# A change to a kernel

A Trainium2 kernel in raw Bass. Each change is traced through the code before it is run; then its result is given, and at the end why.

## The inputs

From the reference program:

~~~python
kernel_name = 'mk_xattn_seq_d2_seqx_r8_737aa5'
~~~

The reference program's inputs, by name, type and shape:

~~~text
x: float32 [16, 128, 256]
ctx_2048: float32 [16, 128, 256]
mask_Bx1xSxS2_ff0: float32 [16, 1, 128, 128]
L0_xattn_Wq: float32 [256, 256]
L0_xattn_bq: float32 [256]
L0_xattn_Wk: float32 [256, 64]
L0_xattn_bk: float32 [64]
L0_xattn_Wv: float32 [256, 64]
L0_xattn_bv: float32 [64]
L0_xattn_Wo: float32 [256, 256]
L0_xattn_bo: float32 [256]
L0_xattn_gamma: float32 [256]
L0_xattn_beta: float32 [256]
L1_xattn_Wq: float32 [256, 256]
L1_xattn_bq: float32 [256]
L1_xattn_Wk: float32 [256, 64]
L1_xattn_bk: float32 [64]
L1_xattn_Wv: float32 [256, 64]
L1_xattn_bv: float32 [64]
L1_xattn_Wo: float32 [256, 256]
L1_xattn_bo: float32 [256]
L1_xattn_gamma: float32 [256]
L1_xattn_beta: float32 [256]
~~~

## The kernel

This version passes the check below. Parts that the changes do not touch are left out, as marked.

~~~python
from contextlib import ExitStack
import concourse.bass as bass
import numpy as np
from concourse import mybir
F32 = mybir.dt.float32
BF16 = mybir.dt.bfloat16
I32 = mybir.dt.int32
ALU = mybir.AluOpType
ACT = mybir.ActivationFunctionType
AX = mybir.AxisListType
P = 128
LAYERS, BATCH, L, S, D = 2, 16, 128, 128, 256
HEADS, KV, HD = 32, 8, 8
GROUP = HEADS // KV
KT = D // P
UNITS = LAYERS * BATCH
PARTS = 3
TERM_ROWS = PARTS * HD * PARTS
MAX_ROW = TERM_ROWS
STACK_ROWS = MAX_ROW + PARTS
RING = 4
STRIPS, PAIR = 4, 2
STRIP = 32
V_COLS = PAIR * (STRIPS * STRIP + HD)
KVD = KV * HD
SCALE = float(HD) ** -0.5
EPS = 1e-6
TWO_ONES = float(np.array([0x3F803F80], np.uint32).view(np.float32)[0])
HALF = GROUP * L // 2
CONTEXT_LOADS = (((0, 1), None), ((1, 2), None), ((2, 5), None), ((5, 8), 0), ((8, 11), 1), ((11, 16), 3))
X_T_LOADS = (((0, 1), None), ((1, 2), None), ((2, 4), None), ((4, 8), 1), ((8, 12), 4), ((12, 16), 7))
X_LOADS = (((0, 2), 1), ((2, 5), 2), ((5, 8), 4), ((8, 12), 6), ((12, 16), 9))
ROWS_PHASE, W_O_PHASE, LATER_W_PHASE = 0, 2, 10
KV_PLAN = {0: ((2, 2, 2), (3, 4, 4), (4, 6, 6)), 1: ((5, 2, 2), (6, 4, 4), (7, 6, 6)),
           2: ((8, 2, 2), (9, 4, 4), (10, 6, 6))}
K_PLAN = {(t, slot): b for t, plan in KV_PLAN.items() for b, slot, _ in plan}
V_PLAN = {(t, slot): b for t, plan in KV_PLAN.items() for b, _, slot in plan}
for n, late in enumerate(range(11, BATCH)):
    K_PLAN[4 + 2 * n, 4] = late
    V_PLAN[5 + 2 * n, 4] = late
O_BANK_PHASES = 2
CLEARED = (0, 4, 8, 16)
LAST_PHASE = UNITS + 4
def live(u):
    return 0 <= u < UNITS
def first_layer(u):
    return 0 <= u < BATCH
def need(engine, sem, count):
    if count > 0:
        engine.wait_ge(sem, count)
def group_of(loads, b):
    return next(n for n, ((low, high), _) in enumerate(loads) if low <= b < high)
def q_reads(u):
    return max(4 * u - 2, 0)
def projected(plan, t, slot):
    return 2 + sum((at, s) < (t, slot) for at, s in plan)
def cross_attention(nc, x, x_t, c_t, mask, w_q, w_kv, w_o, b_q, b_k, b_v, rows, out):
    with ExitStack() as ctx:
        def sb(name, shape, dt):
            return ctx.enter_context(nc.sbuf_tensor(name, shape, dt))
        def sem(name):
            return ctx.enter_context(nc.semaphore(name))
        q_scratch = nc.dram_tensor("q_scratch", (UNITS, PARTS, P, KT * L), BF16).ap()
        k_scratch = nc.dram_tensor("k_scratch", (BATCH, LAYERS, HD, PARTS, KV * S), BF16).ap()
        x_sb = sb("x_sb", [P, BATCH, D], F32)
        xT_sb = sb("xT_sb", [P, BATCH, KT, L], F32)
        cT_sb = sb("cT_sb", [P, BATCH, KT, S], F32)
# ... lines 68 to 70 left out
        wo_sb = sb("wo_sb", [P, LAYERS, KT, D], F32)
        bq_sb = sb("bq_sb", [P, LAYERS, KT], F32)
        bq_scaled = sb("bq_scaled", [P, LAYERS, KT], F32)
        bk_sb = sb("bk_sb", [LAYERS * KVD, 1], F32)
        bv_sb = sb("bv_sb", [P, LAYERS, KVD], F32)
        rows_sb = sb("rows_sb", [P, LAYERS, 3, D], F32)
        identf = sb("identf", [P, P], F32)
        qT = sb("qT", [P, 2, KT * L], F32)
        kT = sb("kT", [P, 2, S], F32)
        q_rest = sb("q_rest", [P, KT * L], F32)
        k_rest = sb("k_rest", [P, S], F32)
        head_q_rest = sb("head_q_rest", [P, L], F32)
        head_k_rest = sb("head_k_rest", [P, S], F32)
        q_parts = sb("q_parts", [P, 2, PARTS, KT * L], BF16)
        k_parts = sb("k_parts", [P, 2, PARTS, S], BF16)
        q_stack = sb("q_stack", [P, RING, HEADS, L], BF16)
        k_stack = sb("k_stack", [P, RING, KV, S], BF16)
        row_max = sb("row_max", [P, 2, HEADS], F32)
# ... lines 89 to 91 left out
        v_ones = sb("v_ones", [P, LAYERS, BATCH, V_COLS], F32)
        probs = sb("probs", [P, 2, KV, GROUP * L], F32)
# ... lines 94 to 96 left out
        attnT = sb("attnT", [P, KT, L], F32)
# ... lines 98 to 110 left out
        def bank(name):
            return ctx.enter_context(nc.psum_tensor(name, [P, 512], F32))
        s_bank = [bank("s_bank0"), bank("s_bank1")]
        t_bank = [bank("t_bank0"), bank("t_bank1")]
        oT_bank = bank("oT_bank")
        o_bank = bank("o_bank")
        qk_bank = bank("qk_bank")
        misc_bank = bank("misc_bank")
        weights_loaded = sem("weights_loaded")
        kv_weights_loaded = sem("kv_weights_loaded")
        biases_loaded = sem("biases_loaded")
        bv_loaded = sem("bv_loaded")
        rows_loaded = sem("rows_loaded")
        wo_loaded = sem("wo_loaded")
# ... lines 125 to 131 left out
        v_padded = sem("v_padded")
        v_padded_later = sem("v_padded_later")
        bias_scaled = sem("bias_scaled")
# ... lines 135 to 141 left out
        k_read = sem("k_read")
        v_ready = sem("v_ready")
        head_q_split = sem("head_q_split")
        head_k_split = sem("head_k_split")
        q_split = sem("q_split")
        k_split = sem("k_split")
        q_stored = [sem("q_stored0"), sem("q_stored1")]
        k_stored = [sem("k_stored0"), sem("k_stored1")]
        q_loaded = sem("q_loaded")
        k_loaded = sem("k_loaded")
        scores_ready = sem("scores_ready")
# ... lines 153 to 158 left out
        exp_done = sem("exp_done")
        oT_ready = sem("oT_ready")
        oT_copied = sem("oT_copied")
# ... lines 162 to 165 left out
        attnT_copied = sem("attnT_copied")
        proj_ready = sem("proj_ready")
# ... lines 168 to 174 left out
        NORM_STEPS = 4
        SPLIT_STEPS = 3
        MAX_STEPS = 4
        def wait_k_split(engine, b):
            if b == 0:
                engine.wait_ge(head_k_split, SPLIT_STEPS)
            else:
                engine.wait_ge(k_split, SPLIT_STEPS * b)
        block = ctx.enter_context(nc.Block())
        @block.sync
        def _(sp):
            def load_context(n):
                (low, high), _ = CONTEXT_LOADS[n]
                sp.dma_start(cT_sb[:, low:high], c_t.rearrange("p (b k) l -> p b k l", b=BATCH)[:, low:high]
                             ).then_inc(context_loaded[n], 16)
            def load_x_t(n):
                (low, high), _ = X_T_LOADS[n]
                sp.dma_start(xT_sb[:, low:high], x_t.rearrange("p (b k) l -> p b k l", b=BATCH)[:, low:high]
                             ).then_inc(x_t_loaded[n], 16)
# ... lines 194 to 196 left out
            def store_q(u):
                if u == 0:
                    sp.wait_ge(head_q_split, 2 + SPLIT_STEPS)
                sp.wait_ge(q_split, SPLIT_STEPS * (u + 1))
                sp.dma_start(q_scratch[u].rearrange("a p n -> p a n"), q_parts[:, u % 2]).then_inc(q_stored[u % 2], 16)
            def store_k(b):
                wait_k_split(sp, b)
                for part in range(PARTS):
                    sp.dma_start(k_scratch[b, :, :, part].rearrange("a d (h s) -> (a d) h s", h=KV),
                                 k_parts[:, b % 2, part]).then_inc(k_stored[b % 2], 16)
            def load_q(u):
                need(sp, scoresT_ready, KV * (u - RING + 1))
                sp.wait_ge(q_stored[u % 2], 16 * (u // 2 + 1))
                need(sp, q_loaded, 16 * u)
                sp.dma_start(q_stack[0:TERM_ROWS, u % RING].rearrange("p h l -> p (h l)"),
                             q_scratch[u].rearrange("a (d h) n -> (a d) (h n)", d=HD).unsqueeze(1)
                             .broadcast_to([PARTS * HD, PARTS, HEADS * L])).then_inc(q_loaded, 16)
            def load_k(u):
                b, layer = u % BATCH, u // BATCH
                if layer == 0:
                    sp.wait_ge(k_stored[b % 2], 16 * PARTS * (b // 2 + 1))
                if u == 0:
                    sp.wait_ge(k_padded, 1)
                need(sp, k_loaded, 16 * u)
                sp.dma_start(k_stack[0:TERM_ROWS, u % RING].rearrange("p h s -> p (h s)"),
                             k_scratch[b, layer].rearrange("d a n -> (d a) n").partition_broadcast(PARTS)
                             ).then_inc(k_loaded, 16)
            def load_max(u):
                sp.wait_ge(max_split, MAX_STEPS * (u + 1))
                need(sp, max_loaded, 16 * u)
                sp.dma_start(q_stack[MAX_ROW:STACK_ROWS, u % RING],
                             max_parts[:, u % 2].rearrange("p (o l) -> p o l", o=1)).then_inc(max_loaded, 16)
            def head():
                sp.dma_start(wq_sb[:, 0], w_q[0].rearrange("(k p) n -> p k n", p=P)).then_inc(weights_loaded, 16)
                load_x_t(0)
                sp.dma_start(wkv_sb[:].rearrange("p k a n -> p k (a n)"),
                             w_kv.rearrange("(k p) n -> p k n", p=P)).then_inc(kv_weights_loaded, 16)
                load_context(0)
                load_x_t(1)
                load_context(1)
                store_q(0)
                store_k(0)
                load_q(0)
                load_k(0)
                load_context(2)
                load_x_t(2)
                store_q(1)
                store_k(1)
            def phase(t):
                if live(t + 1):
                    load_q(t + 1)
                    load_k(t + 1)
                u = t - 5
                if live(u) and not first_layer(u):
                    sp.wait_ge(affine_step, 2 * (u + 1))
                    sp.dma_start(out[u - BATCH], x_sb[:, u - BATCH]).then_inc(y_left, 16)
                if live(t - 1):
                    load_max(t - 1)
                for n, (_, at) in enumerate(CONTEXT_LOADS):
                    if at == t:
                        load_context(n)
                for n, (_, at) in enumerate(X_T_LOADS):
                    if at == t:
                        load_x_t(n)
                if t == ROWS_PHASE:
                    sp.dma_start(rows_sb[:].rearrange("p a r n -> p (a r n)"),
                                 rows.partition_broadcast(P)).then_inc(rows_loaded, 16)
                for n, (_, at) in enumerate(X_LOADS):
                    if at == t:
                        load_x(n)
                if t == W_O_PHASE:
                    sp.dma_start(wo_sb[:, 0], w_o[0].rearrange("(k p) n -> p k n", p=P)).then_inc(wo_loaded, 16)
                if t == LATER_W_PHASE:
                    sp.dma_start(wq_sb[:, 1], w_q[1].rearrange("(k p) n -> p k n", p=P)).then_inc(later_weights_loaded, 16)
                    sp.dma_start(wo_sb[:, 1], w_o[1].rearrange("(k p) n -> p k n", p=P)).then_inc(later_weights_loaded, 16)
                if live(t + 2):
                    store_q(t + 2)
                for slot in range(KV):
                    if (t, slot) in K_PLAN:
                        store_k(K_PLAN[t, slot])
            head()
            for t in range(LAST_PHASE + 1):
                phase(t)
            sp.wait_ge(y_left, 16 * BATCH)
            for n in range(2):
                sp.wait_ge(q_stored[n], 16 * UNITS // 2)
                sp.wait_ge(k_stored[n], 16 * PARTS * BATCH // 2)
        @block.gpsimd
        def _(pool):
            def split(f, rest, parts, step, done):
                need(pool, step, done)
                nc.gpsimd.tensor_tensor(rest, f, parts[0], ALU.subtract).then_inc(step, 1)
                nc.gpsimd.tensor_tensor(parts[1], f, parts[0], ALU.subtract).then_inc(step, 1)
                pool.wait_ge(step, done + 2)
                nc.gpsimd.tensor_tensor(parts[2], rest, parts[1], ALU.subtract).then_inc(step, 1)
            def split_q(u):
                pool.wait_ge(q_read, q_reads(u + 1))
                n = L if u == 0 else KT * L
                split(qT[:, u % 2, 0:n], q_rest[:, 0:n], [q_parts[:, u % 2, a, 0:n] for a in range(PARTS)],
                      q_split, SPLIT_STEPS * u)
            def split_k(b):
                pool.wait_ge(k_read, 2 * (b + 1))
                split(kT[:, b % 2], k_rest[:], [k_parts[:, b % 2, a] for a in range(PARTS)],
                      k_split, SPLIT_STEPS * (b - 1))
            def split_max(u):
                parts, done = max_parts[:, u % 2], MAX_STEPS * u
                pool.wait_ge(max_negated, u + 1)
                need(pool, max_loaded, 16 * (u - 1))
                nc.gpsimd.tensor_copy(parts, max_neg[:]).then_inc(max_split, 1)
# ... lines 306 to 327 left out
            def affine(u):
                layer, b = u // BATCH, u % BATCH
                pool.wait_ge(norm_step, NORM_STEPS * (u + 1))
                nc.gpsimd.tensor_tensor(scaled[:], normed[:], rows_sb[:, layer, 1], ALU.mult).then_inc(affine_step, 1)
                pool.wait_ge(affine_step, 2 * u + 1)
                pool.wait_ge(x_bo_ready, u + 1)
                nc.gpsimd.tensor_tensor(x_sb[:, b], scaled[:], rows_sb[:, layer, 2], ALU.add).then_inc(affine_step, 1)
            def clear_values(low, high, done):
                flat = v_ones[:, :, low:high]
                nc.gpsimd.memset(flat, 0.0).then_inc(v_padded_later, 1)
                pool.wait_ge(v_padded_later, done + 1)
                for layer in range(LAYERS):
                    for a in range(PAIR):
                        first = a * STRIPS * STRIP + PAIR * HD + a
                        nc.gpsimd.memset(v_ones[:, layer, low:high, first:first + 3 * STRIP + 1:STRIP], 1.0
                                         ).then_inc(v_padded_later, 1)
            def head():
                nc.gpsimd.memset(identf[:], 0.0).then_inc(ident_step, 1)
                nc.gpsimd.memset(minus_half[:], -0.5)
                pool.wait_ge(ident_step, 1)
                nc.gpsimd.affine_select(out=identf[:], in_=identf[:], compare_op=ALU.not_equal, fill=1.0, base=0,
                                        pattern=[[-1, P]], channel_multiplier=1).then_inc(ident_step, 1)
                split_q(0)
                clear_values(CLEARED[1], CLEARED[2], 0)
                pool.wait_ge(mask_step, 2)
                nc.gpsimd.partition_all_reduce(mask_any[:], mask_top[:], P, bass.bass_isa.ReduceOp.max
                                               ).then_inc(mask_reduced, 1)
                split_q(1)
                split_k(1)
                clear_values(CLEARED[2], CLEARED[3], 1 + LAYERS * PAIR)
            def phase(t):
                if live(t - 5):
                    affine(t - 5)
                if live(t - 1):
                    split_max(t - 1)
                if live(t - 4):
                    inverse_deviation(t - 4)
                if live(t - 3):
                    add_bias(t - 3)
                if live(t + 2):
                    split_q(t + 2)
                for slot in range(KV):
                    if (t, slot) in K_PLAN:
                        split_k(K_PLAN[t, slot])
# ... lines 372 to 375 left out
        def _(act):
            def exp(u, kv):
                act.wait_ge(scoresT_ready, KV * u + kv + 1)
                if kv == 0:
                    need(act, oT_ready, u - 1)
                nc.scalar.activation(probs[:, u % 2, kv], t_bank[kv % 2][:], ACT.Exp).then_inc(exp_done, 1)
            def read_q(u, k, bank):
                layer = u // BATCH
                act.wait_ge(q_projected, 1 if u == 0 else 2 * (u + 1))
                if k == 0 and u >= 2:
                    act.wait_ge(q_split, SPLIT_STEPS * (u - 1))
                    act.wait_ge(q_stored[u % 2], 16 * (u // 2))
                    if u == 2:
                        act.wait_ge(head_q_split, 2 + SPLIT_STEPS)
                for q in (qT[:, u % 2, k * L:(k + 1) * L], q_parts[:, u % 2, 0, k * L:(k + 1) * L]):
                    nc.scalar.activation(q, bank[:, k * L:(k + 1) * L], ACT.Identity,
                                         bias=bq_scaled[:, layer, k:k + 1], scale=SCALE).then_inc(q_read, 1)
            def read_k(b, source):
                act.wait_ge(k_projected, b + 1)
                if b >= 2:
                    wait_k_split(act, b - 2)
                    act.wait_ge(k_stored[b % 2], 16 * PARTS * (b // 2))
                for k in (kT[:, b % 2], k_parts[:, b % 2, 0]):
                    nc.scalar.activation(k, source[:, 0:S], ACT.Identity, bias=bk_sb[:, 0:1]).then_inc(k_read, 1)
            def copy_oT(u):
                act.wait_ge(oT_ready, u + 1)
                need(act, o_ready, u)
                nc.scalar.activation(oT_sb[:], oT_bank[:], ACT.Copy).then_inc(oT_copied, 1)
            def copy_attnT(u):
                act.wait_ge(attnT_ready, u + 1)
                need(act, proj_ready, u)
                nc.scalar.activation(attnT[:], o_bank[:, 0:D].rearrange("p (k l) -> p k l", k=KT),
                                     ACT.Copy).then_inc(attnT_copied, 1)
            def copy_yT(u):
                act.wait_ge(yT_ready, u + 1)
                nc.scalar.activation(xT_sb[:, u], qk_bank[:, 0:D].rearrange("p (k l) -> p k l", k=KT),
                                     ACT.Copy).then_inc(yT_copied, 1)
            def head():
                act.dma_start(bq_sb[:], b_q).then_inc(biases_loaded, 16)
                act.dma_start(bk_sb[:], b_k).then_inc(biases_loaded, 16)
                for n in range(2):
                    low, high = n * BATCH // 2, (n + 1) * BATCH // 2
                    act.dma_start(mask_sb[:, low:high], mask[low:high].rearrange("b o l s -> l (b o) s")
                                  ).then_inc(mask_loaded[n], 16)
                act.dma_start(bv_sb[:].rearrange("p a n -> p (a n)"), b_v.partition_broadcast(P)).then_inc(bv_loaded, 16)
                act.wait_ge(biases_loaded, 32)
                nc.scalar.activation(bq_scaled[:], bq_sb[:], ACT.Copy, scale=SCALE).then_inc(bias_scaled, 1)
                act.wait_ge(bias_scaled, 1)
                read_q(0, 0, t_bank[0])
                read_k(0, qk_bank)
                read_q(1, 0, o_bank)
                read_q(1, 1, o_bank)
                read_k(1, oT_bank)
            def phase(t):
                def slot(kv):
                    if live(t - 2):
                        exp(t - 2, kv)
                    if kv == 0 and first_layer(t - 5):
                        copy_yT(t - 5)
                    if kv == 2 and live(t - 3):
                        copy_oT(t - 3)
                    if kv in (3, 4) and live(t + 2):
                        read_q(t + 2, kv - 3, qk_bank)
                    if kv == 5 and live(t - 3):
                        copy_attnT(t - 3)
                    if (t, kv) in K_PLAN:
                        read_k(K_PLAN[t, kv], o_bank if t <= O_BANK_PHASES else misc_bank)
                for kv in range(KV):
                    slot(kv)
            head()
# ... lines 446 to 448 left out
        def _(dve):
            def maximum(u, kv):
                dve.wait_ge(scores_ready, KV * u + kv + 1)
                if kv == 0:
                    need(dve, maxT_ready, u - 1)
                nc.vector.tensor_reduce(row_max[:, u % 2, GROUP * kv:GROUP * (kv + 1)],
                                        s_bank[kv % 2][:].rearrange("p (g s) -> p g s", g=GROUP),
                                        AX.X, ALU.max).then_inc(max_done, 1)
            def negate_max(u):
                dve.wait_ge(maxT_ready, u + 1)
                need(dve, max_split, MAX_STEPS * u)
                nc.vector.tensor_scalar(max_neg[:], misc_bank[0:PARTS * HEADS, 0:L], -1.0, None,
                                        ALU.mult).then_inc(max_negated, 1)
            def normalise(u):
                o = o_bank[:].rearrange("p (n c) -> p n c", c=STRIP)
                dve.wait_ge(o_ready, u + 1)
                nc.vector.reciprocal(recip[:], o[:, :, PAIR * HD:PAIR * (HD + 1)]).then_inc(recip_done, 1)
                dve.wait_ge(recip_done, u + 1)
                need(dve, attnT_ready, u)
                nc.vector.tensor_tensor(attn[:].rearrange("p (n a d) -> p n a d", a=PAIR, d=HD),
                                        o[:, :, 0:PAIR * HD].rearrange("p n (a d) -> p n a d", a=PAIR),
                                        recip[:].unsqueeze(3).broadcast_to([P, 16, PAIR, HD]),
                                        ALU.mult).then_inc(o_normed, 1)
            def add_input(u):
                dve.wait_ge(proj_ready, u + 1)
                dve.wait_ge(x_bo_ready, u + 1)
                need(dve, norm_step, NORM_STEPS * u)
                nc.vector.tensor_tensor(z[:], o_bank[:, 0:D], x_bo[:, u % 2], ALU.add).then_inc(norm_step, 1)
            def moments(u):
                done = NORM_STEPS * u
                dve.wait_ge(norm_step, done + 1)
                nc.vector.bn_stats(stats[:], z[:]).then_inc(norm_step, 1)
                dve.wait_ge(norm_step, done + 2)
                nc.vector.bn_aggr(mean_var[:], stats[:]).then_inc(norm_step, 1)
            def standardise(u):
                dve.wait_ge(rstd_step, 2 * (u + 1))
                need(dve, affine_step, 2 * u - 1)
                nc.vector.tensor_scalar(normed[:], z[:], mean_var[:, 0:1], rstd[:, 0:1],
                                        ALU.subtract, ALU.mult).then_inc(norm_step, 1)
            def values(b, source):
                dve.wait_ge(v_projected, b + 1)
                if b == CLEARED[1]:
                    dve.wait_ge(v_padded_later, 1 + LAYERS * PAIR)
                if b == CLEARED[2]:
                    dve.wait_ge(v_padded_later, 2 * (1 + LAYERS * PAIR))
                for layer in range(LAYERS):
                    to = v_ones[:, layer, b].rearrange("p (a x) -> p a x", a=PAIR)[:, :, 0:STRIPS * STRIP]
                    nc.vector.tensor_tensor(
                        to.rearrange("p a (j c) -> p a j c", c=STRIP)[:, :, :, 0:HD],
                        source[:, layer * KVD:(layer + 1) * KVD].rearrange("p (a j d) -> p a j d", a=PAIR, d=HD),
                        bv_sb[:, layer].rearrange("p (a j d) -> p a j d", a=PAIR, d=HD),
                        ALU.add).then_inc(v_ready, 1)
            def clear_values():
                nc.vector.memset(v_ones[:, :, CLEARED[0]:CLEARED[1]], 0.0).then_inc(v_padded, 1)
                dve.wait_ge(v_padded, 1)
                for layer in range(LAYERS):
                    for a in range(PAIR):
                        first = a * STRIPS * STRIP + PAIR * HD + a
                        nc.vector.memset(v_ones[:, layer, CLEARED[0]:CLEARED[1], first:first + 3 * STRIP + 1:STRIP], 1.0
                                         ).then_inc(v_padded, 1)
# ... lines 509 to 522 left out
            def head_key():
                parts = [k_parts[:, 0, a] for a in range(PARTS)]
                dve.wait_ge(k_read, 2)
                nc.vector.tensor_tensor(head_k_rest[:], kT[:, 0], parts[0], ALU.subtract).then_inc(head_k_split, 1)
                nc.vector.tensor_tensor(parts[1], kT[:, 0], parts[0], ALU.subtract).then_inc(head_k_split, 1)
                dve.wait_ge(head_k_split, 2)
                nc.vector.tensor_tensor(parts[2], head_k_rest[:], parts[1], ALU.subtract).then_inc(head_k_split, 1)
            def head():
                nc.vector.memset(k_stack[64:96].rearrange("p r h l -> p (r h l)").bitcast(F32), TWO_ONES
                                 ).then_inc(k_padded, 1)
                clear_values()
                head_query()
                head_key()
                dve.wait_ge(bv_loaded, 16)
                dve.wait_ge(v_padded, 1 + LAYERS * PAIR)
                values(0, misc_bank)
                for n in range(2):
                    dve.wait_ge(mask_loaded[n], 16)
                    nc.vector.tensor_reduce(mask_top[:, n:n + 1], mask_sb[:, n * BATCH // 2:(n + 1) * BATCH // 2],
                                            AX.XY, ALU.max, apply_absolute_value=True).then_inc(mask_step, 1)
                values(1, s_bank[1])
                dve.wait_ge(mask_reduced, 1)
                nc.vector.tensor_tensor(mask_most[:], mask_any[:, 0:1], mask_any[:, 1:2], ALU.max).then_inc(mask_step, 1)
                dve.wait_ge(mask_step, 3)
                nc.vector.tensor_scalar(no_mask_flag[:], mask_most[:], 0.0, None, ALU.is_equal).then_inc(flag_ready, 1)
            def phase(t):
                def slot(kv):
                    if live(t):
                        maximum(t, kv)
                    if kv == 1 and live(t - 1):
                        negate_max(t - 1)
                    if kv == 2 and live(t - 4):
                        add_input(t - 4)
                    if kv == 3 and live(t - 4):
                        moments(t - 4)
                    if kv == 4 and live(t - 3):
                        normalise(t - 3)
                    if kv == 6 and live(t - 4):
                        standardise(t - 4)
                    if (t, kv - 1) in V_PLAN:
                        values(V_PLAN[t, kv - 1], misc_bank)
                for kv in range(KV):
                    slot(kv)
# ... lines 566 to 569 left out
        def _(pe):
            def scores(u, kv, masked):
                n, r = KV * u + kv, u % RING
                if kv == 0:
                    pe.wait_ge(q_loaded, 16 * (u + 1))
                    pe.wait_ge(k_loaded, 16 * (u + 1))
                if n == 1:
                    pe.wait_ge(v_ready, 2 * LAYERS)
                need(pe, max_done, n - 1)
                for g in range(GROUP):
# ... lines 580 to 607 left out
            def key(b, bank):
                for k in range(KT):
                    mm = nc.tensor.matmul(bank[:, 0:S], wkv_sb[:, k, 0], cT_sb[:, b, k],
                                          start=(k == 0), stop=(k == KT - 1))
                mm.then_inc(k_projected, 1)
# ... lines 613 to 617 left out
            def project_q(u, n):
                layer, b = u // BATCH, u % BATCH
                if n == 0:
                    if u > 2:
                        pe.wait_ge(q_read, q_reads(u))
                    need(pe, yT_copied, min(u - 6, BATCH))
                    if u == BATCH:
                        pe.wait_ge(later_weights_loaded, 32)
                    if layer == 0:
                        pe.wait_ge(x_t_loaded[group_of(X_T_LOADS, b)], 16)
                    else:
                        pe.wait_ge(yT_copied, b + 1)
                    if u == 2:
                        pe.wait_ge(k_read, 2)
                query(u, n, qk_bank, n == 0)
            def project_k(b, t):
# ... lines 634 to 637 left out
                    key(b, o_bank)
                else:
                    pe.wait_ge(max_negated, t)
                    pe.wait_ge(v_ready, LAYERS * projected(V_PLAN, t, 4))
                    key(b, misc_bank)
            def project_v(b, t, slot):
                need(pe, max_negated, t)
                if t > O_BANK_PHASES:
                    pe.wait_ge(k_read, 2 * projected(K_PLAN, t, slot))
                pe.wait_ge(v_ready, LAYERS * b)
                value(b, misc_bank)
            def transpose_max(u):
                pe.wait_ge(max_done, KV * (u + 1))
                need(pe, max_negated, u)
                pe.wait_ge(k_read, 2 * projected(K_PLAN, u + 1, 0))
                pe.wait_ge(v_ready, LAYERS * projected(V_PLAN, u + 1, 0))
                for a in range(PARTS):
                    mm = nc.tensor.matmul(misc_bank[a * HEADS:(a + 1) * HEADS, 0:L], row_max[:, u % 2], identf[:],
                                          start=True, stop=True)
                mm.then_inc(maxT_ready, 1)
            def probs_v(u, a, half):
                if half == 0:
                    pe.wait_ge(exp_done, KV * u + STRIPS * (a + 1))
                    if a == 0:
                        need(pe, oT_copied, u)
                        if u == 0:
                            pe.wait_ge(k_read, 4)
                        if first_layer(u):
                            pe.wait_ge(v_ready, LAYERS * (u + 1))
                columns = slice(half * HALF, (half + 1) * HALF)
                for j in range(STRIPS):
                    kv = a * STRIPS + j
                    mm = nc.tensor.matmul(oT_bank[STRIP * j:STRIP * (j + 1), columns],
                                          v_ones[:, u // BATCH, u % BATCH, kv * STRIP:(kv + 1) * STRIP],
                                          probs[:, u % 2, kv, columns], start=(a == 0 and half == 0), stop=(a == PAIR - 1),
                                          skip_group_check=True)
                if a == PAIR - 1 and half == 1:
                    mm.then_inc(oT_ready, 1)
            def transpose_o(u):
                pe.wait_ge(oT_copied, u + 1)
                need(pe, norm_step, NORM_STEPS * (u - 1) + 1)
                pe.wait_ge(k_read, 2 * projected(K_PLAN, O_BANK_PHASES + 1, 0))
                for g in range(GROUP):
                    mm = nc.tensor.transpose(o_bank[:, g * P:(g + 1) * P], oT_sb[:, g * L:(g + 1) * L], identf[:])
                mm.then_inc(o_ready, 1)
            def transpose_attn(u):
                pe.wait_ge(o_normed, u + 1)
                for k in range(KT):
                    mm = nc.tensor.transpose(o_bank[:, k * L:(k + 1) * L], attn[:, k * P:(k + 1) * P], identf[:])
                mm.then_inc(attnT_ready, 1)
            def project_out(u, k):
                if k == 0:
                    pe.wait_ge(attnT_copied, u + 1)
                    if u == 0:
                        pe.wait_ge(wo_loaded, 16)
                mm = nc.tensor.matmul(o_bank[:, 0:D], attnT[:, k], wo_sb[:, u // BATCH, k],
                                      start=(k == 0), stop=(k == KT - 1))
                if k == KT - 1:
                    mm.then_inc(proj_ready, 1)
            def transpose_y(u):
                pe.wait_ge(affine_step, 2 * (u + 1))
                pe.wait_ge(q_read, q_reads(u + 7))
                for k in range(KT):
                    mm = nc.tensor.transpose(qk_bank[:, k * L:(k + 1) * L], x_sb[:, u, k * P:(k + 1) * P], identf[:])
                mm.then_inc(yT_ready, 1)
            def head():
                pe.wait_ge(weights_loaded, 16)
                pe.wait_ge(x_t_loaded[0], 16)
                for n in range(KT):
                    query(0, n, t_bank[n], True)
                pe.wait_ge(kv_weights_loaded, 16)
                pe.wait_ge(context_loaded[0], 16)
                key(0, qk_bank)
                value(0, misc_bank)
                pe.wait_ge(x_t_loaded[1], 16)
                for n in range(KT):
                    query(1, n, o_bank, n == 0)
                pe.wait_ge(context_loaded[1], 16)
                key(1, oT_bank)
                value(1, s_bank[1])
            def phase(t, masked):
                def slot(kv):
                    if live(t):
                        scores(t, kv, masked)
                    if live(t - 2):
                        scoresT(t - 2, kv, masked)
                    if (t, kv) in K_PLAN:
                        project_k(K_PLAN[t, kv], t)
                    if (t, kv) in V_PLAN:
                        project_v(V_PLAN[t, kv], t, kv)
                slot(0)
                if live(t - 4):
                    project_out(t - 4, 1)
                if first_layer(t - 5):
                    transpose_y(t - 5)
                slot(1)
                if live(t - 1):
                    transpose_max(t - 1)
                if live(t - 3):
                    probs_v(t - 3, 1, 0)
                slot(2)
                if live(t - 3):
                    probs_v(t - 3, 1, 1)
                if live(t + 2):
                    project_q(t + 2, 0)
                slot(3)
                if live(t + 2):
                    project_q(t + 2, 1)
                if live(t - 3):
                    transpose_o(t - 3)
                slot(4)
                slot(5)
                if live(t - 3):
                    transpose_attn(t - 3)
                slot(6)
                if live(t - 2):
                    probs_v(t - 2, 0, 0)
                slot(7)
                if live(t - 2):
                    probs_v(t - 2, 0, 1)
                if live(t - 3):
                    project_out(t - 3, 0)
            head()
            pe.wait_ge(ident_step, 2)
            pe.wait_ge(flag_ready, 1)
# ... lines 763 to 769 left out
def kernel(**inputs):
    import concourse.bacc as bacc
    from concourse.bass_utils import run_bass_kernel_spmd
    def both(name):
        return [np.asarray(inputs[f"L{n}_xattn_{name}"]) for n in range(LAYERS)]
# ... lines 775 to 778 left out
    def features_first(a):
        return a.reshape(BATCH, L, KT, P).transpose(3, 0, 2, 1).reshape(P, BATCH * KT, L)
# ... lines 781 to 795 left out
    args = [nc.dram_tensor(name, a.shape, mybir.dt.from_np(a.dtype), kind="ExternalInput").ap()
            for name, a in arrays.items()]
    result = nc.dram_tensor("result", (BATCH, L, D), F32, kind="ExternalOutput").ap()
    cross_attention(nc, *args, result)
    done = run_bass_kernel_spmd(nc, [arrays], core_ids=[0])
    return done.results[0]["result"]
~~~

## The check

Each version is built for the chip and then run in the instruction-level simulator with its race detector on. The run must end, and the outputs must be finite and agree with the reference within bounds. A version can fail by a data race, a semaphore race, a deadlock, NaN or inf, wrong values, a read of memory that it has not written, or a refusal by the build. The simulator fills memory that was never written with NaN and refuses most reads of bytes that still belong to an earlier tile.

## Change 1, to the kernel above

~~~diff
--- before.py
+++ after.py
@@ -18,7 +18,8 @@
 TERM_ROWS = PARTS * HD * PARTS
 MAX_ROW = TERM_ROWS
 STACK_ROWS = MAX_ROW + PARTS
-RING = 4
+RING, KEY_RING, PARTS_RING = 4, 3, 8
+STORES = 4
 STRIPS, PAIR = 4, 2
 STRIP = 32
 V_COLS = PAIR * (STRIPS * STRIP + HD)
@@ -26,20 +27,21 @@
 SCALE = float(HD) ** -0.5
 EPS = 1e-6
 TWO_ONES = float(np.array([0x3F803F80], np.uint32).view(np.float32)[0])
-HALF = GROUP * L // 2
 CONTEXT_LOADS = (((0, 1), None), ((1, 2), None), ((2, 5), None), ((5, 8), 0), ((8, 11), 1), ((11, 16), 3))
 X_T_LOADS = (((0, 1), None), ((1, 2), None), ((2, 4), None), ((4, 8), 1), ((8, 12), 4), ((12, 16), 7))
 X_LOADS = (((0, 2), 1), ((2, 5), 2), ((5, 8), 4), ((8, 12), 6), ((12, 16), 9))
 ROWS_PHASE, W_O_PHASE, LATER_W_PHASE = 0, 2, 10
+K_SLOT, V_SLOT = 3, 5
 KV_PLAN = {0: ((2, 2, 2), (3, 4, 4), (4, 6, 6)), 1: ((5, 2, 2), (6, 4, 4), (7, 6, 6)),
            2: ((8, 2, 2), (9, 4, 4), (10, 6, 6))}
 K_PLAN = {(t, slot): b for t, plan in KV_PLAN.items() for b, slot, _ in plan}
 V_PLAN = {(t, slot): b for t, plan in KV_PLAN.items() for b, _, slot in plan}
 for n, late in enumerate(range(11, BATCH)):
-    K_PLAN[4 + 2 * n, 4] = late
-    V_PLAN[5 + 2 * n, 4] = late
+    K_PLAN[4 + 2 * n, K_SLOT] = late
+    V_PLAN[5 + 2 * n, V_SLOT] = late
 O_BANK_PHASES = 2
-CLEARED = (0, 4, 8, 16)
+CLEARED = (0, 4, 8, 12, 16)
+CLEAR_STEPS = 1 + LAYERS * PAIR
 LAST_PHASE = UNITS + 4
 def live(u):
     return 0 <= u < UNITS
@@ -61,7 +63,7 @@
         def sem(name):
             return ctx.enter_context(nc.semaphore(name))
         q_scratch = nc.dram_tensor("q_scratch", (UNITS, PARTS, P, KT * L), BF16).ap()
-        k_scratch = nc.dram_tensor("k_scratch", (BATCH, LAYERS, HD, PARTS, KV * S), BF16).ap()
+        k_scratch = nc.dram_tensor("k_scratch", (BATCH, PARTS, LAYERS, HD, KV * S), BF16).ap()
         x_sb = sb("x_sb", [P, BATCH, D], F32)
         xT_sb = sb("xT_sb", [P, BATCH, KT, L], F32)
         cT_sb = sb("cT_sb", [P, BATCH, KT, S], F32)
@@ -76,13 +78,13 @@
         rows_sb = sb("rows_sb", [P, LAYERS, 3, D], F32)
         identf = sb("identf", [P, P], F32)
         qT = sb("qT", [P, 2, KT * L], F32)
-        kT = sb("kT", [P, 2, S], F32)
+        kT = sb("kT", [P, KEY_RING, S], F32)
         q_rest = sb("q_rest", [P, KT * L], F32)
         k_rest = sb("k_rest", [P, S], F32)
         head_q_rest = sb("head_q_rest", [P, L], F32)
         head_k_rest = sb("head_k_rest", [P, S], F32)
         q_parts = sb("q_parts", [P, 2, PARTS, KT * L], BF16)
-        k_parts = sb("k_parts", [P, 2, PARTS, S], BF16)
+        k_parts = sb("k_parts", [P, PARTS_RING, PARTS, S], BF16)
         q_stack = sb("q_stack", [P, RING, HEADS, L], BF16)
         k_stack = sb("k_stack", [P, RING, KV, S], BF16)
         row_max = sb("row_max", [P, 2, HEADS], F32)
@@ -146,7 +148,7 @@
         q_split = sem("q_split")
         k_split = sem("k_split")
         q_stored = [sem("q_stored0"), sem("q_stored1")]
-        k_stored = [sem("k_stored0"), sem("k_stored1")]
+        k_stored = [sem(f"k_stored{n}") for n in range(STORES)]
         q_loaded = sem("q_loaded")
         k_loaded = sem("k_loaded")
         scores_ready = sem("scores_ready")
@@ -201,9 +203,9 @@
                 sp.dma_start(q_scratch[u].rearrange("a p n -> p a n"), q_parts[:, u % 2]).then_inc(q_stored[u % 2], 16)
             def store_k(b):
                 wait_k_split(sp, b)
-                for part in range(PARTS):
-                    sp.dma_start(k_scratch[b, :, :, part].rearrange("a d (h s) -> (a d) h s", h=KV),
-                                 k_parts[:, b % 2, part]).then_inc(k_stored[b % 2], 16)
+                need(sp, k_stored[b % STORES], 16 * (b // STORES))
+                sp.dma_start(k_scratch[b].rearrange("c a d (h s) -> (a d h) c s", h=KV), k_parts[:, b % PARTS_RING]
+                             ).then_inc(k_stored[b % STORES], 16)
             def load_q(u):
                 need(sp, scoresT_ready, KV * (u - RING + 1))
                 sp.wait_ge(q_stored[u % 2], 16 * (u // 2 + 1))
@@ -214,13 +216,13 @@
             def load_k(u):
                 b, layer = u % BATCH, u // BATCH
                 if layer == 0:
-                    sp.wait_ge(k_stored[b % 2], 16 * PARTS * (b // 2 + 1))
+                    sp.wait_ge(k_stored[b % STORES], 16 * (b // STORES + 1))
                 if u == 0:
                     sp.wait_ge(k_padded, 1)
-                need(sp, k_loaded, 16 * u)
-                sp.dma_start(k_stack[0:TERM_ROWS, u % RING].rearrange("p h s -> p (h s)"),
-                             k_scratch[b, layer].rearrange("d a n -> (d a) n").partition_broadcast(PARTS)
-                             ).then_inc(k_loaded, 16)
+                need(sp, k_loaded, 16 * PARTS * u)
+                for part in range(PARTS):
+                    sp.dma_start(k_stack[part * HD * PARTS:(part + 1) * HD * PARTS, u % RING].rearrange("p h s -> p (h s)"),
+                                 k_scratch[b, :, layer].rearrange("c d n -> d c n")).then_inc(k_loaded, 16)
             def load_max(u):
                 sp.wait_ge(max_split, MAX_STEPS * (u + 1))
                 need(sp, max_loaded, 16 * u)
@@ -234,6 +236,7 @@
                 load_context(0)
                 load_x_t(1)
                 load_context(1)
+                sp.dma_start(bv_sb[:].rearrange("p a n -> p (a n)"), b_v.partition_broadcast(P)).then_inc(bv_loaded, 16)
                 store_q(0)
                 store_k(0)
                 load_q(0)
@@ -278,9 +281,10 @@
             for t in range(LAST_PHASE + 1):
                 phase(t)
             sp.wait_ge(y_left, 16 * BATCH)
+            for n in range(STORES):
+                sp.wait_ge(k_stored[n], 16 * BATCH // STORES)
             for n in range(2):
                 sp.wait_ge(q_stored[n], 16 * UNITS // 2)
-                sp.wait_ge(k_stored[n], 16 * PARTS * BATCH // 2)
         @block.gpsimd
         def _(pool):
             def split(f, rest, parts, step, done):
@@ -296,7 +300,7 @@
                       q_split, SPLIT_STEPS * u)
             def split_k(b):
                 pool.wait_ge(k_read, 2 * (b + 1))
-                split(kT[:, b % 2], k_rest[:], [k_parts[:, b % 2, a] for a in range(PARTS)],
+                split(kT[:, b % KEY_RING], k_rest[:], [k_parts[:, b % PARTS_RING, a] for a in range(PARTS)],
                       k_split, SPLIT_STEPS * (b - 1))
             def split_max(u):
                 parts, done = max_parts[:, u % 2], MAX_STEPS * u
@@ -332,10 +336,10 @@
                 pool.wait_ge(affine_step, 2 * u + 1)
                 pool.wait_ge(x_bo_ready, u + 1)
                 nc.gpsimd.tensor_tensor(x_sb[:, b], scaled[:], rows_sb[:, layer, 2], ALU.add).then_inc(affine_step, 1)
-            def clear_values(low, high, done):
-                flat = v_ones[:, :, low:high]
-                nc.gpsimd.memset(flat, 0.0).then_inc(v_padded_later, 1)
-                pool.wait_ge(v_padded_later, done + 1)
+            def clear_values(n):
+                low, high = CLEARED[n + 1:n + 3]
+                nc.gpsimd.memset(v_ones[:, :, low:high], 0.0).then_inc(v_padded_later, 1)
+                pool.wait_ge(v_padded_later, n * CLEAR_STEPS + 1)
                 for layer in range(LAYERS):
                     for a in range(PAIR):
                         first = a * STRIPS * STRIP + PAIR * HD + a
@@ -347,14 +351,15 @@
                 pool.wait_ge(ident_step, 1)
                 nc.gpsimd.affine_select(out=identf[:], in_=identf[:], compare_op=ALU.not_equal, fill=1.0, base=0,
                                         pattern=[[-1, P]], channel_multiplier=1).then_inc(ident_step, 1)
+                clear_values(0)
+                clear_values(1)
                 split_q(0)
-                clear_values(CLEARED[1], CLEARED[2], 0)
                 pool.wait_ge(mask_step, 2)
                 nc.gpsimd.partition_all_reduce(mask_any[:], mask_top[:], P, bass.bass_isa.ReduceOp.max
                                                ).then_inc(mask_reduced, 1)
                 split_q(1)
                 split_k(1)
-                clear_values(CLEARED[2], CLEARED[3], 1 + LAYERS * PAIR)
+                clear_values(2)
             def phase(t):
                 if live(t - 5):
                     affine(t - 5)
@@ -392,10 +397,11 @@
                                          bias=bq_scaled[:, layer, k:k + 1], scale=SCALE).then_inc(q_read, 1)
             def read_k(b, source):
                 act.wait_ge(k_projected, b + 1)
-                if b >= 2:
-                    wait_k_split(act, b - 2)
-                    act.wait_ge(k_stored[b % 2], 16 * PARTS * (b // 2))
-                for k in (kT[:, b % 2], k_parts[:, b % 2, 0]):
+                if b >= KEY_RING:
+                    wait_k_split(act, b - KEY_RING)
+                if b >= PARTS_RING:
+                    act.wait_ge(k_stored[b % STORES], 16 * ((b - PARTS_RING) // STORES + 1))
+                for k in (kT[:, b % KEY_RING], k_parts[:, b % PARTS_RING, 0]):
                     nc.scalar.activation(k, source[:, 0:S], ACT.Identity, bias=bk_sb[:, 0:1]).then_inc(k_read, 1)
             def copy_oT(u):
                 act.wait_ge(oT_ready, u + 1)
@@ -413,13 +419,12 @@
             def head():
                 act.dma_start(bq_sb[:], b_q).then_inc(biases_loaded, 16)
                 act.dma_start(bk_sb[:], b_k).then_inc(biases_loaded, 16)
+                act.wait_ge(biases_loaded, 32)
+                nc.scalar.activation(bq_scaled[:], bq_sb[:], ACT.Copy, scale=SCALE).then_inc(bias_scaled, 1)
                 for n in range(2):
                     low, high = n * BATCH // 2, (n + 1) * BATCH // 2
                     act.dma_start(mask_sb[:, low:high], mask[low:high].rearrange("b o l s -> l (b o) s")
                                   ).then_inc(mask_loaded[n], 16)
-                act.dma_start(bv_sb[:].rearrange("p a n -> p (a n)"), b_v.partition_broadcast(P)).then_inc(bv_loaded, 16)
-                act.wait_ge(biases_loaded, 32)
-                nc.scalar.activation(bq_scaled[:], bq_sb[:], ACT.Copy, scale=SCALE).then_inc(bias_scaled, 1)
                 act.wait_ge(bias_scaled, 1)
                 read_q(0, 0, t_bank[0])
                 read_k(0, qk_bank)
@@ -430,16 +435,19 @@
                 def slot(kv):
                     if live(t - 2):
                         exp(t - 2, kv)
-                    if kv == 0 and first_layer(t - 5):
+                    if kv == 1 and first_layer(t - 5):
                         copy_yT(t - 5)
                     if kv == 2 and live(t - 3):
                         copy_oT(t - 3)
-                    if kv in (3, 4) and live(t + 2):
-                        read_q(t + 2, kv - 3, qk_bank)
-                    if kv == 5 and live(t - 3):
+                    if kv in (4, 5) and live(t + 2):
+                        read_q(t + 2, kv - 4, qk_bank)
+                    if kv == 6 and live(t - 3):
                         copy_attnT(t - 3)
-                    if (t, kv) in K_PLAN:
-                        read_k(K_PLAN[t, kv], o_bank if t <= O_BANK_PHASES else misc_bank)
+                    if t <= O_BANK_PHASES:
+                        if (t, kv) in K_PLAN:
+                            read_k(K_PLAN[t, kv], o_bank)
+                    elif kv == KV - 1 and (t, K_SLOT) in K_PLAN:
+                        read_k(K_PLAN[t, K_SLOT], misc_bank)
                 for kv in range(KV):
                     slot(kv)
             head()
@@ -487,10 +495,9 @@
                                         ALU.subtract, ALU.mult).then_inc(norm_step, 1)
             def values(b, source):
                 dve.wait_ge(v_projected, b + 1)
-                if b == CLEARED[1]:
-                    dve.wait_ge(v_padded_later, 1 + LAYERS * PAIR)
-                if b == CLEARED[2]:
-                    dve.wait_ge(v_padded_later, 2 * (1 + LAYERS * PAIR))
+                for n in range(3):
+                    if b == CLEARED[n + 1]:
+                        dve.wait_ge(v_padded_later, (n + 1) * CLEAR_STEPS)
                 for layer in range(LAYERS):
                     to = v_ones[:, layer, b].rearrange("p (a x) -> p a x", a=PAIR)[:, :, 0:STRIPS * STRIP]
                     nc.vector.tensor_tensor(
@@ -534,7 +541,7 @@
                 head_query()
                 head_key()
                 dve.wait_ge(bv_loaded, 16)
-                dve.wait_ge(v_padded, 1 + LAYERS * PAIR)
+                dve.wait_ge(v_padded, CLEAR_STEPS)
                 values(0, misc_bank)
                 for n in range(2):
                     dve.wait_ge(mask_loaded[n], 16)
@@ -547,16 +554,16 @@
                 nc.vector.tensor_scalar(no_mask_flag[:], mask_most[:], 0.0, None, ALU.is_equal).then_inc(flag_ready, 1)
             def phase(t):
                 def slot(kv):
+                    if kv == 5 and live(t - 3):
+                        normalise(t - 3)
                     if live(t):
                         maximum(t, kv)
                     if kv == 1 and live(t - 1):
                         negate_max(t - 1)
+                    if kv == 1 and live(t - 4):
+                        add_input(t - 4)
                     if kv == 2 and live(t - 4):
-                        add_input(t - 4)
-                    if kv == 3 and live(t - 4):
                         moments(t - 4)
-                    if kv == 4 and live(t - 3):
-                        normalise(t - 3)
                     if kv == 6 and live(t - 4):
                         standardise(t - 4)
                     if (t, kv - 1) in V_PLAN:
@@ -572,7 +579,7 @@
                 n, r = KV * u + kv, u % RING
                 if kv == 0:
                     pe.wait_ge(q_loaded, 16 * (u + 1))
-                    pe.wait_ge(k_loaded, 16 * (u + 1))
+                    pe.wait_ge(k_loaded, 16 * PARTS * (u + 1))
                 if n == 1:
                     pe.wait_ge(v_ready, 2 * LAYERS)
                 need(pe, max_done, n - 1)
@@ -638,7 +645,7 @@
                     key(b, o_bank)
                 else:
                     pe.wait_ge(max_negated, t)
-                    pe.wait_ge(v_ready, LAYERS * projected(V_PLAN, t, 4))
+                    pe.wait_ge(v_ready, LAYERS * projected(V_PLAN, t, K_SLOT))
                     key(b, misc_bank)
             def project_v(b, t, slot):
                 need(pe, max_negated, t)
@@ -655,23 +662,20 @@
                     mm = nc.tensor.matmul(misc_bank[a * HEADS:(a + 1) * HEADS, 0:L], row_max[:, u % 2], identf[:],
                                           start=True, stop=True)
                 mm.then_inc(maxT_ready, 1)
-            def probs_v(u, a, half):
-                if half == 0:
-                    pe.wait_ge(exp_done, KV * u + STRIPS * (a + 1))
-                    if a == 0:
-                        need(pe, oT_copied, u)
-                        if u == 0:
-                            pe.wait_ge(k_read, 4)
-                        if first_layer(u):
-                            pe.wait_ge(v_ready, LAYERS * (u + 1))
-                columns = slice(half * HALF, (half + 1) * HALF)
+            def probs_v(u, a):
+                pe.wait_ge(exp_done, KV * u + STRIPS * (a + 1))
+                if a == 0:
+                    need(pe, oT_copied, u)
+                    if u == 0:
+                        pe.wait_ge(k_read, 4)
+                    if first_layer(u):
+                        pe.wait_ge(v_ready, LAYERS * (u + 1))
                 for j in range(STRIPS):
                     kv = a * STRIPS + j
-                    mm = nc.tensor.matmul(oT_bank[STRIP * j:STRIP * (j + 1), columns],
+                    mm = nc.tensor.matmul(oT_bank[STRIP * j:STRIP * (j + 1)],
                                           v_ones[:, u // BATCH, u % BATCH, kv * STRIP:(kv + 1) * STRIP],
-                                          probs[:, u % 2, kv, columns], start=(a == 0 and half == 0), stop=(a == PAIR - 1),
-                                          skip_group_check=True)
-                if a == PAIR - 1 and half == 1:
+                                          probs[:, u % 2, kv], start=(a == 0), stop=(a == PAIR - 1))
+                if a == PAIR - 1:
                     mm.then_inc(oT_ready, 1)
             def transpose_o(u):
                 pe.wait_ge(oT_copied, u + 1)
@@ -685,15 +689,14 @@
                 for k in range(KT):
                     mm = nc.tensor.transpose(o_bank[:, k * L:(k + 1) * L], attn[:, k * P:(k + 1) * P], identf[:])
                 mm.then_inc(attnT_ready, 1)
-            def project_out(u, k):
-                if k == 0:
-                    pe.wait_ge(attnT_copied, u + 1)
-                    if u == 0:
-                        pe.wait_ge(wo_loaded, 16)
-                mm = nc.tensor.matmul(o_bank[:, 0:D], attnT[:, k], wo_sb[:, u // BATCH, k],
-                                      start=(k == 0), stop=(k == KT - 1))
-                if k == KT - 1:
-                    mm.then_inc(proj_ready, 1)
+            def project_out(u):
+                pe.wait_ge(attnT_copied, u + 1)
+                if u == 0:
+                    pe.wait_ge(wo_loaded, 16)
+                for k in range(KT):
+                    mm = nc.tensor.matmul(o_bank[:, 0:D], attnT[:, k], wo_sb[:, u // BATCH, k],
+                                          start=(k == 0), stop=(k == KT - 1))
+                mm.then_inc(proj_ready, 1)
             def transpose_y(u):
                 pe.wait_ge(affine_step, 2 * (u + 1))
                 pe.wait_ge(q_read, q_reads(u + 7))
@@ -726,37 +729,31 @@
                     if (t, kv) in V_PLAN:
                         project_v(V_PLAN[t, kv], t, kv)
                 slot(0)
-                if live(t - 4):
-                    project_out(t - 4, 1)
                 if first_layer(t - 5):
                     transpose_y(t - 5)
+                if live(t - 4):
+                    project_out(t - 4)
                 slot(1)
                 if live(t - 1):
                     transpose_max(t - 1)
                 if live(t - 3):
-                    probs_v(t - 3, 1, 0)
+                    probs_v(t - 3, 1)
                 slot(2)
-                if live(t - 3):
-                    probs_v(t - 3, 1, 1)
                 if live(t + 2):
                     project_q(t + 2, 0)
                 slot(3)
                 if live(t + 2):
                     project_q(t + 2, 1)
+                slot(4)
                 if live(t - 3):
                     transpose_o(t - 3)
-                slot(4)
                 slot(5)
+                slot(6)
+                if live(t - 2):
+                    probs_v(t - 2, 0)
                 if live(t - 3):
                     transpose_attn(t - 3)
-                slot(6)
-                if live(t - 2):
-                    probs_v(t - 2, 0, 0)
                 slot(7)
-                if live(t - 2):
-                    probs_v(t - 2, 0, 1)
-                if live(t - 3):
-                    project_out(t - 3, 0)
             head()
             pe.wait_ge(ident_step, 2)
             pe.wait_ge(flag_ready, 1)
~~~

### Trace

1. The hunks, in order.
   - Constants: `KEY_RING` 3, `PARTS_RING` 8, `STORES` 4, `K_SLOT` 3, `V_SLOT` 5, a five-entry `CLEARED`, `CLEAR_STEPS` 5. `HALF` goes.
   - Buffers: `k_scratch` reordered, `kT` 3 slots, `k_parts` 8 slots, four `k_stored` semaphores.
   - SP: one store per key, three loads per unit on `k_loaded`, `bv_sb` load, end waits.
   - Pool: `split_k` indices, three `clear_values` ranges, two before `split_q(0)`.
   - ACT: `read_k` guards, head order, slots of `copy_yT`, `read_q`, `copy_attnT` and late `read_k`.
   - DVE: clear waits, `normalise` before `maximum(t,5)`, `add_input` at 1, `moments` at 2.
   - PE: `k_loaded` count, undivided `probs_v` and `project_out`, new order in the phase.

2. Space. Growth is 6144-1536=4608 bytes for `k_parts` and 512 for `kT`. Printed buffers in bytes, the small `bq_sb`, `bq_scaled` and `bk_sb` apart: x, xT, cT 49152; wo 4096; bv 512; rows 6144; identf 512; qT 2048; kT 1536; q_rest 1024; three key or head rests 1536; q_parts 3072; k_parts 6144; q_stack 32768; k_stack 8192; row_max 256; v_ones 34816; probs 32768; attnT 1024. That is 185600. From their uses, the hidden ones come to about wq 4096, wkv 2048, mask 8192, x_bo 2048, oT_sb 2048, attn, z, normed, scaled 4096, max buffers about 1536, plus small ones: about 24.1 thousand. The total is near 209.7 thousand against about 208 KiB usable (the Trainium skill's SBUF page). It fits, with a margin that depends on hidden declarations.

3. Key store. The destination `c a d (h s) -> (a d h) c s` has strides a=8192, d=1024, h=128 elements, so the three merge into 128 rows of step 128. The shape [128,3,128] equals `k_parts[:, b % 8]`. Partition order (a,d,h) is the one the old store used.

4. Key load. `k_scratch[b, :, layer]` is [3,8,1024], viewed as [8,3,1024]; it fills 24 rows of 1024 in order d*3+c. The old image was `(d a)` repeated three times, so rows 0-23, 24-47 and 48-71 hold the same content as before. Element counts agree at 24576. The SBUF side steps partitions only in dim 0.

5. Can two loads confuse `k_loaded`? For u=0 three DMAs give 48. Load 1 waits `16 * PARTS * 1`=48; load 31 waits 1488. `scores(u)` waits 48(u+1), which needs all three loads. Partial sums never matter, because the next triple starts only at the full count. Slot reuse: `load_q(u)` waits `scoresT_ready` 8(u-3) on SP ahead of `load_k(u)`; for u=4 that is 8, unit 0 finished. Layer 1 loads follow the layer 0 wait for the same b on SP.

6. `k_stored`: store b waits 16*(b//4), so each semaphore has one store in flight. `load_k(0)` waits 16 on n=0, `load_k(15)` waits 64 on n=3, and the end waits 64 each. `read_k(8)` overwrites slot 0 after `k_stored[0]`>=16 (store 0); `read_k(12)` waits 32, store 4; `read_k(15)` waits 32 on n=3, store 7. Pool writes parts 1 and 2 only after that `k_read`, so the order is inherited.

7. `kT` slots: `read_k(3)` waits `head_k_split` 3; `read_k(4)` waits `k_split` 3; `read_k(15)` waits 36, split 12. Does phase 0 stall? ACT slot 6 needs `split_k(1)`, issued in the Pool head. Phase 1 slot 2 needs split 2, which Pool reaches after `split_q(2)`, fed by ACT slots 4 and 5 of phase 0. No cycle forms there.

8. Clears: ranges (4,8), (8,12), (12,16), with first-memset waits 1, 6, 11. The DVE waits are 5, 10, 15 at b=4, 8, 12. Range (0,4) is cleared by DVE, so all 16 are covered and values(12) cannot precede its clear. The earlier Pool position depends only on `ident_step`.

9. Head moves: `bv_loaded` receives 16 from SP before SP waits for any split, and DVE waits 16. ACT waits for `biases_loaded` 32 before issuing the mask loads; DVE needs the masks only after `values(0)`, and ACT's wait depends on its own two DMAs alone.

10. `qk_bank` in phase t: `transpose_y(t-5)` waits `q_read` 4(t+2)-2, meaning units through t+1 are read. ACT copies it at slot 1; `project_q(t+2,0)` waits `yT_copied` t-4, that very copy. For t=5: `transpose_y(0)` waits 26, and the copy gives 1, `need` is 1. The exp ahead of the copy needs PE slot 1, which sits before `project_q`. Acyclic.

11. `o_bank` in phase t: `project_out(t-4)` waits `attnT_copied` t-3, copied at slot 6 of phase t-1. DVE `add_input(t-4)` waits `proj_ready`. `transpose_o(t-3)` waits `norm_step` 4(t-4)+1, that add. `normalise` waits `o_ready`, `transpose_attn` waits `o_normed`, `copy_attnT` waits `attnT_ready`, and the next `project_out` waits that copy. Each engine change on the bank has a wait. At t=3, `transpose_o(0)` also waits `k_read` 22, all o_bank keys.

12. Could `normalise` before `maximum(t,5)` lock? PE slots up to 4 need `max_done` 8t+3, satisfied by maximum(t,2). After `transpose_o`, slot 5 needs 8t+4 and slot 6 needs 8t+5, maximum(t,4). `transpose_attn` needs only `normalise`; slot 7 needs maximum(t,5), which follows it. ACT slot 6 waits for `transpose_attn`, preceded on PE by `probs_v(t-2,0)`, needing exp up to kv 3 only. It advances.

13. `misc_bank`: key 11 at (4,3) waits `max_negated` 4 and `v_ready` 22. ACT reads at slot 7. Phase 5 `transpose_max(4)` waits `k_read` 24; value 11 at (5,5) waits 24 and `max_negated` 5; DVE reads it at kv 6; phase 6 `transpose_max(5)` waits `v_ready` 24. Last: key 15 at phase 12, value 15 at phase 13, the same pattern. Pool `split_k` and SP `store_k` wait for slot 7 at the end of their phase and are needed by nothing earlier.

14. `oT_bank`: four strips at partitions 0, 32, 64, 96, each with start at a=0 and stop at a=1 over 512 columns. By the Trainium skill's PSUM page the zero region is bank × quadrant, so no strip clears another, and 512 fp32 is one bank. Without halves there is no second group in a quadrant, so dropping `skip_group_check` leaves one ordinary group each. a=0 of u waits `oT_copied` u; a=1 waits `exp_done` 8u+8; `v_ready` covers first-layer units.

15. `z`: `add_input(u)` keeps `norm_step` 4u, and `moments` follows at kv 2. `x_bo` for t-4 comes from the previous Pool phase; add_bias and inverse_deviation are partly hidden, with counts unchanged. project_k's o_bank lines, scores, scoresT, split_max, value, query, head_query, load_x and kernel are also partly hidden; no verdict rests on them.

16. Weighing: no printed chain breaks. The riskiest new access is ACT's write to the reused `k_parts` slot while a store may read it, closed by `act.wait_ge(k_stored[b % STORES], 16 * ((b - PARTS_RING) // STORES + 1))`. The residual risks are SBUF space and hidden waits. The forecast is a pass.

Verdict before the run: it passes the check (chance of passing: 86 in 100).

### Result

The version passed the check.

## Why change 1 passed

A near version failed with a semaphore race:

~~~text
SemaphoreRace: SP (I-99) waits for semaphore $146 k_stored0 >= 32, which can be met by SP (I-90) (incremented it to 32) and also by SP (I-94) (incremented it to 48): on hardware the wait may pass after either.
~~~

From that version to this one:

~~~diff
--- before.py
+++ after.py
@@ -20,4 +20,5 @@
 STACK_ROWS = MAX_ROW + PARTS
 RING, KEY_RING, PARTS_RING = 4, 3, 8
+STORES = 4
 STRIPS, PAIR = 4, 2
 STRIP = 32
@@ -148,5 +149,5 @@
         k_split = sem("k_split")
         q_stored = [sem("q_stored0"), sem("q_stored1")]
-        k_stored = [sem("k_stored0"), sem("k_stored1")]
+        k_stored = [sem(f"k_stored{n}") for n in range(STORES)]
         q_loaded = sem("q_loaded")
         k_loaded = sem("k_loaded")
@@ -203,6 +204,7 @@
             def store_k(b):
                 wait_k_split(sp, b)
+                need(sp, k_stored[b % STORES], 16 * (b // STORES))
                 sp.dma_start(k_scratch[b].rearrange("c a d (h s) -> (a d h) c s", h=KV), k_parts[:, b % PARTS_RING]
-                             ).then_inc(k_stored[b % 2], 16)
+                             ).then_inc(k_stored[b % STORES], 16)
             def load_q(u):
                 need(sp, scoresT_ready, KV * (u - RING + 1))
@@ -215,5 +217,5 @@
                 b, layer = u % BATCH, u // BATCH
                 if layer == 0:
-                    sp.wait_ge(k_stored[b % 2], 16 * (b // 2 + 1))
+                    sp.wait_ge(k_stored[b % STORES], 16 * (b // STORES + 1))
                 if u == 0:
                     sp.wait_ge(k_padded, 1)
@@ -280,7 +282,8 @@
                 phase(t)
             sp.wait_ge(y_left, 16 * BATCH)
+            for n in range(STORES):
+                sp.wait_ge(k_stored[n], 16 * BATCH // STORES)
             for n in range(2):
                 sp.wait_ge(q_stored[n], 16 * UNITS // 2)
-                sp.wait_ge(k_stored[n], 16 * BATCH // 2)
         @block.gpsimd
         def _(pool):
@@ -398,5 +401,5 @@
                     wait_k_split(act, b - KEY_RING)
                 if b >= PARTS_RING:
-                    act.wait_ge(k_stored[b % 2], 16 * ((b - PARTS_RING) // 2 + 1))
+                    act.wait_ge(k_stored[b % STORES], 16 * ((b - PARTS_RING) // STORES + 1))
                 for k in (kT[:, b % KEY_RING], k_parts[:, b % PARTS_RING, 0]):
                     nc.scalar.activation(k, source[:, 0:S], ACT.Identity, bias=bk_sb[:, 0:1]).then_inc(k_read, 1)
~~~

The easiest place to break was key storing. The old `read_k` waited `act.wait_ge(k_stored[b % 2], 16 * PARTS * (b // 2))`, so store b-2 had landed before key b could be split and stored. With `PARTS_RING` 8 that wait starts only at b=8, so SP can issue several stores first.

In the near version, stores 2 and 4 both go out in phase 0 on `k_stored0`, and `load_k(2)` then waits for 32. The message says that wait can be met by I-90 or I-94. These are likely stores 2 and 4, and I-99 likely `load_k(2)`. On a chip, increments from store 4 could fill the count before store 2 had landed. The DMA page says this of two DMAs in flight that share a semaphore, so page and message agree.

Here stores 2 and 4 use different semaphores. Within one semaphore, `need(sp, k_stored[b % STORES], 16 * (b // STORES))` holds store b until store b-4 is complete. Without that wait, store 7 could be issued in phase 1 while store 3 is still in flight, before `load_k(3)` waits for 16 on the same semaphore in phase 2 (not run). The deciding rule, from the message and the DMA page, is that only one set of increments may be able to meet a wait.

The trace in hindsight. The forecast was right. Step 6 decided it: "each semaphore has one store in flight", which the near version's run confirms as the live risk, although the step did not follow `load_k(2)` or `load_k(3)` by hand.

Step 9 is false in "`bv_loaded` receives 16 from SP before SP waits for any split": only the issue precedes that wait, and the 16 arrives on completion. `dve.wait_ge(bv_loaded, 16)` is what protects the read.

Step 2 rested on estimated sizes of hidden buffers. The pass settles that the build finds the space. It also settles, for the simulator only, the doubt of step 16 about hidden waits. The recounted values in steps 5 to 8 and 10 to 13 hold.

To carry over. When a deeper buffer ring removes a wait that also kept DMAs on a shared semaphore apart, list which DMAs can be in flight at each wait on it, and find what orders each increment that the wait does not count after that wait or after the increments it counts.
